# A change to a kernel

A Trainium2 kernel in raw Bass. Each change is traced through the code before it is run; then its result is given, and at the end why.

## The inputs

The reference program's inputs, by name, type and shape:

~~~text
L0_attn_hidden_states: float32 [2, 512, 256]
L0_attn_Wq: float32 [256, 256]
L0_attn_Wk: float32 [256, 64]
L0_attn_Wv: float32 [256, 64]
L0_attn_Wo: float32 [256, 256]
L0_ffn_w_gate_up: float32 [2048, 256]
L0_ffn_w_down: float32 [256, 1024]
L1_attn_W_in: float32 [768, 256]
L1_attn_b_in: float32 [768]
L1_attn_W_out: float32 [256, 256]
L1_attn_b_out: float32 [256]
L1_ffn_router_w: float32 [256, 8]
L1_ffn_gate_w: float32 [8, 256, 512]
L1_ffn_up_w: float32 [8, 256, 512]
L1_ffn_down_w: float32 [8, 512, 256]
~~~

## The kernel

This version passes the check below. Parts that the changes do not touch are left out, as marked.

~~~python
from contextlib import ExitStack
import numpy as np
import concourse.bass as bass
from concourse import mybir
ALU = mybir.AluOpType
ACT = mybir.ActivationFunctionType
F32 = mybir.dt.float32
BF16 = mybir.dt.bfloat16
F32R = mybir.dt.float32r
I32 = mybir.dt.int32
AX = mybir.AxisListType.X
P = 128
B, S, D = 2, 512, 256
TOK = B * S
NT = TOK // P
TB = S // P
KD = D // P
HEADS, KVH, HD = 16, 4, 16
GR = HEADS // KVH
QKH = HEADS + KVH
INTER = 1024
NI = INTER // P
E, EI = 8, 512
KE = EI // P
EW = 2 * KD * EI + KE * D
MT = TOK // P + E - 1
SLOTS = MT * P
SPLIT = 3
WARM_UP = 14
NSTACK = 6
KS = NSTACK * HD
KM = KS + SPLIT
RW = D + 4
TOKEN_COL, PROB_COL = D, D + 1
XR = TOK // P
FIRST_EXPERTS = 3
SURE = TOK // P
VW = 32
QK_AT = 8192 + 2048 + NI * S
WGU_AT = 4096
LN_EPS = 1e-5
UNITS = B * KVH
STEPS = UNITS * TB
ROT = D // 2
def const_columns():
    widths = [("ident", P), ("before", P), ("ones", P), ("cos0", TB * 8), ("sin0e", TB * 4), ("sin0o", TB * 4),
              ("cos1", TB * ROT), ("sin1e", TB * ROT // 2), ("sin1o", TB * ROT // 2),
              ("desc", E), ("full", NT), ("lower", E * E), ("tile_id", MT), ("token", NT)]
    at, out = 0, {}
    for name, w in widths:
        out[name] = (at, w)
        at += w
    return out, at
# ... lines 54 to 56 left out
    def put(name, a):
        lo, w = cols[name]
        c[:, lo:lo + w] = np.asarray(a, np.float32).reshape(-1, w) if np.asarray(a).size != w else np.ravel(a)
    def angles(dim):
        inv = (np.float32(1.0) / np.float32(10000.0) ** (np.arange(0, dim, 2, dtype=np.float32) / np.float32(dim)))
        pos = np.arange(S, dtype=np.float32)
        f = (pos[:, None] * inv[None, :]).astype(np.float32)
        return f.reshape(TB, P, dim // 2).transpose(1, 0, 2)
# ... lines 65 to 83 left out
def empty_row():
    r = np.zeros((P, RW), np.float32)
    r.view(np.int32)[:, TOKEN_COL] = TOK
    return r
SCORES_OF = ((0, 4), (4, 9), (9, 13), (13, 16))
SLACK, AHEAD = 5, 16
class Clock:
    PE = {"prob": .22, "score": .22, "values": .9, "stack_T": .45, "gate": .65, "up": .65, "down": .43, "heads_norm": .43, "max_rows": .22,
          "attn_T": .43, "wo": 1.7, "wo_half": 1.7, "rows_T": .43, "logits": 3.4}
    AFTER = .07
    ROWS_MOVED = 3.7
    def __init__(self):
        self.now = {"pe": 0., "act": 0., "dve": 0.}
        self.done = {}
    def needs(self, item):
        kind = item[0]
# ... lines 100 to 107 left out
        if kind in ("gate", "up", "down"):
            bank = {"gate": "bank6", "up": "bank7"}.get(kind, "bank" + str(6 + item[1] % 2))
            return [(bank,)] if item[2] == 0 else []
        if kind == "heads_norm":
# ... lines 112 to 114 left out
        if kind in ("stack_T", "attn_T", "wo", "rows_T", "logits"):
            return [("misc",)]
        return []
    def start(self, item):
        return max([self.now["pe"]] + [self.done.get(k, 0.) for k in self.needs(item)])
    def other(self, engine, time, what, since=0.):
        self.now[engine] = max(self.now[engine], since + self.AFTER) + time
        self.done[what] = self.now[engine] + self.AFTER
    def run(self, item):
        kind = item[0]
        if kind in self.PE:
# ... lines 126 to 145 left out
        elif kind in ("heads_norm", "wo"):
            self.other("dve", {"heads_norm": .8, "wo": 1.3}[kind], ("misc",), t)
        elif kind in ("stack_T", "attn_T", "rows_T", "logits"):
            self.other("act", {"stack_T": .9, "logits": .1}.get(kind, .48), ("misc",), t)
        elif kind == "round":
            self.other("act", .48, ("rounded",))
        elif kind == "norm_apply":
            self.other("act", 2., ("norm",))
        elif kind in ("slots", "norm_sums", "norm_root"):
            self.other("dve", {"slots": .55, "norm_sums": 1.2, "norm_root": .7}[kind], (kind,))
def attention_plan():
# ... lines 157 to 162 left out
    cost = {"gate": 3, "up": 3, "down": 2}
    total = sum(cost[f[0]] for f in fill)
    spent = 0
    after = {}
    def due(step, h, *stages):
        after.setdefault((step, h), []).extend(stages)
# ... lines 169 to 187 left out
    end = [("heads_out", UNITS - 1), qkv1[0], ("heads_norm", UNITS - 1), qkv1[1], ("routing_start",), ("attn_T", last, 1), qkv1[2],
           ("wo", last, 0), ("norm_sums", last, 0), ("wo", last, 1), ("norm_sums", last, 1),
           *[("norm_root", last, stage) for stage in range(4)], ("norm_apply", last), *qkv1[3:],
           ("rows_T", last, 0), ("rows_T", last, 1), ("rope1", 0), ("logits", last)]
    plan = []
    def early(n):
        nonlocal spent
        for _ in range(n):
            f = fill.pop(0)
            spent += cost[f[0]]
            plan.append(f)
# ... lines 199 to 206 left out
    plan += [("max_rows", 0)]
    early(4)
    start = spent
    clock = Clock()
    def put(item, pace):
        nonlocal spent
        while fill and (spent < pace - SLACK or spent < pace + AHEAD and clock.start(item) > clock.now["pe"] + 0.1
                        and clock.start(fill[0]) < clock.start(item) - 0.1):
            f = fill.pop(0)
            spent += cost[f[0]]
            clock.run(f)
            plan.append(f)
        clock.run(item)
        plan.append(item)
    for n in range(STEPS):
        u, t = divmod(n, TB)
        due_from, due_to = (16 * ((n + 1) // TB + 1) + m for m in SCORES_OF[(n + 1) % TB])
        scores = [("score", m) for m in range(due_from, due_to) if m < 16 * UNITS]
        if n == 0:
            scores = [("score", 16 + m) for m in range(SCORES_OF[1][1])]
        for hh in range(GR):
            pace = start + (total - start) * (GR * n + hh + 1) / (GR * STEPS)
            items = [("prob", n, hh)]
            if hh == 1 and n > 0:
                items.append(("values", n - 1))
            cut = -(-len(scores) // (GR - hh))
            items += scores[:cut]
            scores = scores[cut:]
            if u + 1 < UNITS and (t, hh) == (TB - 1, 0):
                items.append(("max_rows", u + 1))
            if u + 1 < UNITS and (t, hh) == (TB - 2, 2):
                items.append(("max_parts", u + 1))
            for item in items + after.pop((n, hh), []):
                put(item, pace)
    plan += fill
    fill = []
    plan += [("values", STEPS - 1)] + end
    assert not after
    assert not fill
    return plan
def side_work(i):
    return {0: [("q", 2)], 1: [("q", 3), ("norm", 1)], 2: [("sum", 1)], 3: [("branch", 2)], 4: [("branch", 3)]}.get(i, [])
def two_gated_blocks(nc, x_in, wqkv_in, wo_in, wgu_in, wdn_in, win_in, bin_in, wout_in, bout_in,
                     router_in, experts_in, const_in, empty_in, out):
    cols, cwidth = const_columns()
    plan = attention_plan()
    early_c = cols["cos1"][0]
    xs_dram = nc.dram_tensor("slot_rows", (SLOTS, RW), F32, kind="Internal").ap()
    y_dram = nc.dram_tensor("expert_results", (TOK, D), F32, kind="Internal").ap()
    with ExitStack() as ctx:
        def sb(name, shape, dt=F32):
            return ctx.enter_context(nc.sbuf_tensor(name, shape, dt))
        def sem(name):
            return ctx.enter_context(nc.semaphore(name))
        def two_views(name, shape, parts):
            with nc.sbuf_tensor(name, shape, F32) as whole:
                pass
            assert sum(words for words, _ in parts) == int(np.prod(shape[1:]))
            return [whole] + [sb(f"{name}_{n}", [P, words], dt) for n, (words, dt) in enumerate(parts)]
        x = sb("x", [P, NT, D])
        xn, x_high0, w_high_rest = two_views("xn", [P, NT, RW], [(TB * RW, F32R), (TB * RW, F32R)])
        xnT, x_low_words = two_views("xnT", [P, KD, TOK], [(KD * TOK, F32R)])
        gx = sb("gx", [P, NT, D])
        Wm, _, x_high1, _ = two_views("experts", [P, E * EW], [(QK_AT, F32), (KD * S, F32R), (E * EW - QK_AT - KD * S, F32)])
        Sa, _, w_low_words, _ = two_views("shared", [P, 10240], [(WGU_AT, F32), (2 * KD * INTER, F32R), (10240 - WGU_AT - 2 * KD * INTER, F32)])
        late, w_high_words = two_views("late_weights", [P, 3 * INTER], [(3 * INTER, F32R)])
        wl0 = sb("wl0", [P, 1280])
        win = late[:, 0:6 * D].rearrange("p (k n) -> p k n", k=KD)
        wout = late[:, 6 * D:8 * D].rearrange("p (k n) -> p k n", k=KD)
        bin_b = late[:, 8 * D:11 * D]
        bout_b = late[:, 11 * D:12 * D]
        router = sb("router", [P, KD, E])
        cst = sb("cst", [P, cwidth])
        identb = sb("identb", [P, P], BF16)
        tanh_g = sb("tanh_g", [P, 2, 512])
        gated = sb("gated", [P, 2, 512])
        xs = sb("xs", [P, 3, RW])
        xsT = sb("xsT", [P, 2, D])
        bn = sb("bn", [P, NT, 6])
        mv = sb("mv", [P, NT, 2])
        st1 = sb("st1", [P, 6, NT])
        small = sb("small", [P, 3, 80])
        smi = sb("smi", [P, NT], I32)
# ... lines 290 to 294 left out
        mparts = sb("mparts", [P, TB, SPLIT, GR], BF16)
        acol = sb("acol", [P, 4])
        def slot_row(i, lo=0, hi=RW):
            a = i % XR
            if a < 3:
                return xs[:, a, lo:hi]
            return late[:, (a - 3) * RW + lo:(a - 3) * RW + hi]
        def const(name):
            lo, w = cols[name]
            return cst[:, lo:lo + w]
        def before_tile(level, shift=0):
            at_ = 14 * E * level + (4 - shift) * E
            return tanh_g[:, 1, at_:at_ + NT * E + E]
        onehot = before_tile(0, -1)
        ident = const("ident")
        wqkv = wl0[:, 0:768].rearrange("p (k n) -> p k n", k=KD)
        wo = wl0[:, 768:1280].rearrange("p (k n) -> p k n", k=KD)
        at = [0]
        def in_experts(words):
            at[0] += words
            assert at[0] <= E * EW
            return Wm[:, at[0] - words:at[0]]
        qs = in_experts(8192).bitcast(BF16).rearrange("p (b h s) -> p b h s", b=B, h=HEADS)
        ks = in_experts(2048).bitcast(BF16).rearrange("p (b h s) -> p b h s", b=B, h=KVH)
        hT = in_experts(NI * S).rearrange("p (i s) -> p i s", i=NI)
        assert at[0] == QK_AT
        qk = in_experts(NT * QKH * HD).rearrange("p (j n) -> p j n", j=NT)
        vaug = in_experts(NT * KVH * VW).rearrange("p (j g c) -> p j g c", j=NT, g=KVH)
        an = in_experts(TB * D).rearrange("p (t n) -> p t n", t=TB)
        anT = in_experts(KD * S).rearrange("p (k s) -> p k s", k=KD)
        oTs = xs[:].rearrange("p a n -> p (a n)")[:, 0:S]
        mrow = in_experts(512).bitcast(BF16).rearrange("p (a s) -> p a s", a=2)
        late_expert = at[0] // EW
        stack_words = in_experts(TB * QKH * KS // 2)
        stack = stack_words.bitcast(BF16).rearrange("p (n c) -> p n c", c=KS)
        probs = Sa[:, 0:4096].rearrange("p (a h s) -> p a h s", a=2, h=GR)
        wgu = Sa[:, WGU_AT:WGU_AT + 2 * KD * INTER].rearrange("p (k n) -> p k n", k=KD)
        wdn = Sa[:, 8192:10240].rearrange("p (i n) -> p i n", i=NI)
        rot_a = gx[:, 0:5, :].rearrange("p a b -> p (a b)")
        qkv1 = (stack_words[:, 0:TB * 3 * D].rearrange("p (j n) -> p j n", j=TB), Sa[:, 0:TB * 3 * D].rearrange("p (j n) -> p j n", j=TB))
        kv = Sa[:, 6144:8192].rearrange("p (j n) -> p j n", j=NT)
        rope_t = Sa[:, 8192:10240]
        yg = Sa[:, 0:2048].rearrange("p (j n) -> p j n", j=NT)
        ya = Sa[:, 4096:6144].rearrange("p (j n) -> p j n", j=NT)
        hmT = Sa[:, 8192:9216].rearrange("p (a n) -> p a n", a=2)
        wsc = Sa[:, 9216:10240].rearrange("p (b k n) -> p b k n", b=B, k=KD)
        ysb = bin_b[:, 0:2 * D].rearrange("p (a n) -> p a n", a=2)
        ytanh = bin_b[:, 2 * D:3 * D]
        squares = wl0[:, 1024:1280]
        hm = wl0[:, 0:1024].rearrange("p (a n) -> p a n", a=2)
        def w_high(k, lo, hi):
            if (k, lo // INTER) == (KD - 1, 1):
                return w_high_rest[:, lo - INTER:hi - INTER]
            return w_high_words[:, 2 * INTER * k + lo:2 * INTER * k + hi]
        def w_low(k, lo, hi):
            return w_low_words[:, 2 * INTER * k + lo:2 * INTER * k + hi]
        def x_high(b, k):
            return (x_high1 if b else x_high0)[:, S * k:S * k + S]
        def x_low(b, k):
            return x_low_words[:, TOK * k + S * b:TOK * k + S * b + S]
        weight_pieces = [(k, INTER * half) for half in range(2) for k in range(KD)]
        ps = ctx.enter_context(nc.psum_tensor("ps", [P, 8, 512], F32))
        misc = ps[:, 5, :]
        miscb = misc.bitcast(BF16)
        x_in_s = [sem(f"x_loaded{b}") for b in range(B)]
        names = ("acol_psum acol_ready act_step attn_T_ready branch_free branch_psum branch_ready const_loaded "
                 "cos1 counts down_ready down_tanh dve_step e_down e_gate e_gated e_h e_tanh e_up end_free exp_done first_part "
                 "experts_here gate_free gate_ready heads_T heads_copied hmT_ready hm_T identb_ready ksum_sq "
                 "kv_ready kv_summed late_loaded layer1_loaded norm_ready qkv1_copied bias_added w_high_ready w_low_ready x_high_ready x_low_ready logits max_done misc_free mparts_ready mrow_psum  onehot "
                 "out_ready parts_done parts_in pool_step prob_ready product_done product_ready qT_psum qT_ready qk_copied qkv1_psum "
                 "qkv1_ready qkv_psum results_stored rope_q rows_T rows_norm scattered score_ready slots "
                 "slots_copied slots_emptied stack_T stack_copied stack_copied2 std_ready tanh_done tile_experts "
                 "up_free up_ready v_copied values_done vone wdn_loaded wgu_loaded wo_loaded wo_ready "
                 "wqkv_loaded wsc_ready x1_part xnT_psum xnT_ready xsT_ready xs_T y_half y_ready y_tanh ").split()
        s = {n: sem(n) for n in names}
        row_sem = [sem(f"max_rows_moved{a}") for a in range(2)]
        y_store = [sem(f"y_stored{a}") for a in range(2)]
        exp_loaded = [sem(f"expert{e}_in") for e in range(E)]
        x_sem = [sem(f"slot_rows_loaded{a}") for a in range(XR)]
        result_sem = [sem(f"results_loaded{q}") for q in range(NT // 2)]
        out_sem = [sem(f"out_stored{q}") for q in range(NT // 2)]
        block = ctx.enter_context(nc.Block())
        def score_at(m):
            u, r = divmod(m, 16)
            return u // KVH, u % KVH, r // TB, r % TB
        bank_use = {}
        uses = {6: 0, 7: 0}
        misc_use = {}
        end_bank = {("attn_T", B - 1, 1): 2, ("wo", B - 1, 0): 0, ("wo", B - 1, 1): 1, ("rows_T", B - 1, 0): 0, ("rows_T", B - 1, 1): 1,
                    ("logits", B - 1): 2}
        end_use = {it: n for n, it in enumerate(end_bank)}
        for it in plan:
            if it in end_bank:
                continue
            if it[0] in ("gate", "up") and it[2] == 0:
                b_ = 6 if it[0] == "gate" else 7
            elif it[0] == "down" and it[2] == 0:
                b_ = 6 + it[1] % 2
            elif it[0] in ("max_rows", "heads_norm", "attn_T", "wo", "rows_T", "logits") or it[:2] == ("stack_T", 1):
                misc_use[it] = len(misc_use)
                continue
            else:
                continue
            bank_use[it[:2]] = (b_, uses[b_])
            uses[b_] += 1
        def place(it):
            if it in end_bank:
                return ps[:, end_bank[it], :], s["end_free"], end_use[it] + 1
            return misc, s["misc_free"], misc_use[it] + 1
        branch_bank = (7, 6, 7, 7)
        q_bank = (0, 1, 7, 7)
        def biased(j):
            return j + 1 if j < 1 else j
        def qkv1_bank(j):
            lo = 6 if j % 2 == 0 else 3
            return ps[:, lo:lo + 2, :]
        free_sem = {6: s["gate_free"], 7: s["up_free"]}
        stack_order = [it[2] for it in plan if it[:2] == ("stack_T", 0)]
        stack_bank = (4, 5, 2, 3)
        def stacked(b, c, n):
            src = ps[0:KS, stack_bank[n % 4] if b == 0 else 5, :].bitcast(BF16)
            dst = qs[0:KS, b, 2 * c:2 * c + 2, :] if c < 8 else ks[0:KS, b, 2 * c - 16:2 * c - 14, :]
            return src, dst
        def tiles_from(eng, n_tiles, i, tile, drain):
            if i == MT:
                drain(i)
                return
            with eng.If(n_tiles > i):
                tile(i)
                tiles_from(eng, n_tiles, i + 1, tile, drain)
            with eng.Else():
                drain(i)
        def place_in_stack(a, h0=0, h1=QKH):
            return stack.rearrange("p (j h) c -> p j h c", j=TB)[:, :, h0:h1, HD * a:HD * a + HD]
        def prepare(b, stage, eng, ops, chain):
            rows = qk[:, TB * b:TB * b + TB, :].rearrange("p j (h c) -> p j h c", c=HD)
            heads = qk[:, TB * b:TB * b + TB, :].rearrange("p j (h c) -> p (j h) c", c=HD)
            rot = rows[:, :, :, 0:8]
            pair = rot.rearrange("p j h (r two) -> p j h r two", two=2)
            ta = rot_a[:, 0:TB * QKH * 8].rearrange("p (j h c) -> p j h c", j=TB, h=QKH)
            tb = rot_a[:, TB * QKH * 8:TB * QKH * 16].rearrange("p (j h c) -> p j h c", j=TB, h=QKH)
            tbp = tb.rearrange("p j h (r two) -> p j h r two", two=2)
            res = rot_a[:, 0:TB * QKH * HD].rearrange("p (n c) -> p n c", c=HD)
            res4 = res.rearrange("p (j h) c -> p j h c", j=TB)
            shape4 = [P, TB, QKH, 4]
            angle = lambda name, c, shape: const(name).rearrange("p (j o c) -> p j o c", j=TB, o=1).to_broadcast(shape)
            slot = place_in_stack
            if stage == 0:
                eng.wait_ge(s["qk_copied"], 2 * (b + 1))
                if b:
                    eng.wait_ge(s["parts_done"], b)
                    eng.wait_ge(s["const_loaded"], 16)
# ... lines 447 to 478 left out
        def key_norms(b, eng, ops, chain):
            eng.wait_ge(s["ksum_sq"], b + 1)
            chain(ops.tensor_scalar_max(st1[:, 0, TB * b:TB * b + TB], st1[:, 3, TB * b:TB * b + TB], 1e-24))
            for stage in range(4):
                inverse_root(TB * b, TB * b + TB, stage, ops, chain)
# ... lines 484 to 505 left out
            def expert_here(e):
                sp.wait_ge(exp_loaded[e], 16)
                sp.sem_inc(s["experts_here"], 1)
            def load_rows(i):
                sp.dma_start(slot_row(i), xs_dram[P * i:P * i + P, :]).then_inc(x_sem[i % XR], 16)
# ... lines 511 to 526 left out
            def reload_rows(i):
                if i + XR < MT:
                    sp.wait_ge(s["xs_T"], i + 1)
                    sp.wait_ge(y_store[i % 2], 16 * (i // 2 + 1))
                    load_rows(i + XR)
# ... lines 532 to 552 left out
            def lower_weights(piece):
                k, lo = weight_pieces[piece]
                pool.wait_ge(s["w_high_ready"], piece + 1)
                w = wgu[:, k, lo:lo + INTER]
                nc.gpsimd.tensor_tensor(w_low(k, lo, lo + INTER), w, w_high(k, lo, lo + INTER).bitcast(F32), ALU.subtract).then_inc(s["w_low_ready"], 1)
            def lower_rows(b):
                for k in range(KD):
                    pool.wait_ge(s["x_high_ready"], KD * b + k + 1)
                    pool.wait_ge(s["qkv_psum"], TB * (b + 1))
                    xk = xnT[:, k, S * b:S * b + S]
                    nc.gpsimd.tensor_tensor(x_low(b, k), xk, x_high(b, k).bitcast(F32), ALU.subtract).then_inc(s["x_low_ready"], 1)
# ... lines 564 to 569 left out
            def chain(ins):
                steps[0] += 1
                ins.then_inc(s["pool_step"], 1)
                pool.wait_ge(s["pool_step"], steps[0])
# ... lines 574 to 576 left out
            def key_times_value(b):
                pool.wait_ge(s["rope_q"], b + 1)
                nc.gpsimd.tensor_tensor(kv[:, TB * b:TB * b + TB, :], qkv1[b][:, :, D:2 * D], qkv1[b][:, :, 2 * D:3 * D], ALU.mult
                                        ).then_inc(s["kv_ready"], 1)
# ... lines 581 to 595 left out
            def store(i):
                pool.wait_ge(s["y_ready"], i + 1)
                nc.gpsimd.indirect_dma_start(
                    out=y_dram[:, :], out_offset=bass.IndirectOffsetOnAxis(ap=slot_row(i, TOKEN_COL, TOKEN_COL + 1).bitcast(I32), axis=0),
                    in_=ysb[:, i % 2, :], in_offset=None, bounds_check=TOK - 1, oob_is_err=False).then_inc(y_store[i % 2], 16)
            def all_stored(n):
                for a in range(2):
                    pool.wait_ge(y_store[a], 16 * ((n + 1 - a) // 2))
                pool.sem_inc(s["results_stored"], 1)
# ... lines 605 to 614 left out
        def _(act):
            steps = [0]
            def chain(ins):
                steps[0] += 1
                ins.then_inc(s["act_step"], 1)
                act.wait_ge(s["act_step"], steps[0])
            def apply_norm(b):
                act.wait_ge(s["std_ready"], B + b + 1)
                act.wait_ge(s["up_ready"], NI)
                for j in range(TB * b, TB * b + TB):
                    nc.scalar.activation(xn[:, j, 0:D], x[:, j, :], ACT.Identity, scale=st1[:, 4, j:j + 1], bias=st1[:, 5, j:j + 1]
                                         ).then_inc(s["rows_norm"], 1)
# ... lines 627 to 629 left out
            def projections(b):
                lo = 4 - 4 * b
                act.wait_ge(s["qkv_psum"], TB * (b + 1))
                for c in range(2):
                    nc.scalar.activation(qk[:, TB * b + 2 * c:TB * b + 2 * c + 2, :], ps[:, lo + 2 * c:lo + 2 * c + 2, 0:QKH * HD],
                                         ACT.Copy).then_inc(s["qk_copied"], 1)
                nc.scalar.activation(vaug[:, TB * b:TB * b + TB, :, 0:HD],
                                     ps[:, lo:lo + TB, QKH * HD:QKH * HD + KVH * HD].rearrange("p j (g c) -> p j g c", g=KVH),
                                     ACT.Copy).then_inc(s["v_copied"], 1)
            def round_weights(piece):
                k, lo = weight_pieces[piece]
                nc.scalar.activation(w_high(k, lo, lo + INTER), wgu[:, k, lo:lo + INTER], ACT.Copy).then_inc(s["w_high_ready"], 1)
            def round_rows(b, k):
                act.wait_ge(s["xnT_ready"], KD * (b + 1))
                nc.scalar.activation(x_high(b, k), xnT[:, k, S * b:S * b + S], ACT.Copy).then_inc(s["x_high_ready"], 1)
# ... lines 645 to 656 left out
            projections(1)
            def key_squares(b):
                for j in range(TB * b, TB * b + TB):
                    act.wait_ge(s["rope_q"], b + 1)
                    chain(nc.scalar.activation(squares, qkv1[b][:, j % TB, D:2 * D], ACT.Square, accum_out=st1[:, 2, j:j + 1]))
                nc.scalar.activation(st1[:, 3, TB * b:TB * b + TB], st1[:, 2, TB * b:TB * b + TB], ACT.Copy).then_inc(s["ksum_sq"], 1)
            for it in plan:
# ... lines 664 to 719 left out
                elif kind == "attn_T":
                    n = KD * it[1] + it[2]
                    act.wait_ge(s["attn_T_ready"], n + 1)
                    if it[1] > 0:
                        act.wait_ge(s["wo_ready"], TB // 2 * it[1])
                    bank, read, _ = place(it)
                    nc.scalar.activation(anT[:, it[2], :], bank, ACT.Copy).then_inc(read, 1)
            def q_copy(n):
                b, k = divmod(n, KD)
                act.wait_ge(s["qT_psum"], n + 1)
                nc.scalar.activation(xnT[:, k, S * b:S * b + S], ps[:, q_bank[n], :], ACT.Copy).then_inc(s["qT_ready"], 1)
            def xsT_copy(i):
                act.wait_ge(s["xs_T"], i + 1)
                if i >= 2:
                    act.wait_ge(s["e_up"], i - 1)
                nc.scalar.activation(xsT[:, i % 2, :], ps[:, 4, 0:D], ACT.Copy).then_inc(s["xsT_ready"], 1)
            def hmT_copy(i):
                act.wait_ge(s["hm_T"], i + 1)
                if i >= 2:
                    act.wait_ge(s["e_down"], i - 1)
                nc.scalar.activation(hmT[:, i % 2, :], ps[:, 5, :], ACT.Copy).then_inc(s["hmT_ready"], 1)
            def result_tanh(k):
                act.wait_ge(s["y_half"], k + 1)
                if k:
                    act.wait_ge(s["y_ready"], k)
                nc.scalar.activation(ytanh, ysb[:, k % 2, :], ACT.Tanh).then_inc(s["y_tanh"], 1)
            def tile(i):
                act.wait_ge(s["e_gate"], i + 1)
                if i >= 2:
                    act.wait_ge(s["e_h"], i - 1)
                nc.scalar.activation(tanh_g[:, i % 2, :], ps[:, i % 2, :], ACT.Tanh, scale=0.5).then_inc(s["e_tanh"], 1)
                if i:
                    hmT_copy(i - 1)
                if i + 1 < MT:
                    xsT_copy(i + 1)
                if i:
                    result_tanh(i - 1)
            def rest(i):
                hmT_copy(i - 1)
                result_tanh(i - 1)
            key_squares(0)
            q_copy(0)
            q_copy(1)
            xsT_copy(0)
            for i in range(SURE):
                tile(i)
                if i == 0:
                    key_squares(1)
                for kind, n in side_work(i):
                    if kind == "q":
                        q_copy(n)
            n_tiles = act.value_load(tiles_n[0:1, 0:1], min_val=SURE, max_val=MT)
            tiles_from(act, n_tiles, SURE, tile, rest)
        @block.vector
        def _(dve):
            steps = [0]
            def chain(ins):
                steps[0] += 1
                ins.then_inc(s["dve_step"], 1)
                dve.wait_ge(s["dve_step"], steps[0])
            def norm_sums(j0, j1):
                for j in range(j0, j1):
                    last = nc.vector.bn_stats(bn[:, j, :], x[:, j, :])
                chain(last)
                for j in range(j0, j1):
                    last = nc.vector.bn_aggr(mv[:, j, :], bn[:, j, :])
                chain(last)
            def norm_root(b, stage):
                j0, j1 = TB * b, TB * b + TB
                if stage == 0:
                    chain(nc.vector.tensor_scalar_add(st1[:, 0, j0:j1], mv[:, j0:j1, 1], LN_EPS))
                inverse_root(j0, j1, stage, nc.vector, chain)
                if stage == 3:
                    nc.vector.scalar_tensor_tensor(st1[:, 5, j0:j1], mv[:, j0:j1, 0], -1.0, st1[:, 4, j0:j1], ALU.mult, ALU.mult
                                                   ).then_inc(s["std_ready"], 1)
            def apply_norm(layer, b):
                dve.wait_ge(s["std_ready"], B * layer + b + 1)
                for j in range(TB * b, TB * b + TB):
                    nc.vector.tensor_scalar(xn[:, j, 0:D], x[:, j, :], st1[:, 4, j:j + 1], st1[:, 5, j:j + 1], ALU.mult, ALU.add
                                            ).then_inc(s["rows_norm"], 1)
            for b in range(B):
                dve.wait_ge(x_in_s[b], 16)
                norm_sums(TB * b, TB * b + TB)
                for stage in range(4):
                    norm_root(b, stage)
                apply_norm(0, b)
            dve.wait_ge(s["const_loaded"], 16)
            nc.vector.tensor_copy(identb[:], ident).then_inc(s["identb_ready"], 1)
            for k in range(KD):
                dve.wait_ge(s["xnT_psum"], KD + k + 1)
                nc.vector.tensor_copy(xnT[:, k, S:2 * S], ps[:, KD + k, :]).then_inc(s["xnT_ready"], 1)
            def qkv1_bias(j):
                dve.wait_ge(s["qkv1_psum"], j + 1)
                if j == 0:
                    dve.wait_ge(s["stack_T"], 10 * B)
                nc.vector.tensor_tensor(qkv1[j // TB][:, j % TB, :], qkv1_bank(j).rearrange("p a n -> p (a n)")[:, 0:3 * D], bin_b, ALU.add
                                        ).then_inc(s["qkv1_ready"], 1)
            def rope1(b):
                r2 = qkv1[b][:, :, 0:2 * D].rearrange("p j (q n) -> p j q n", q=2)
                rot = r2[:, :, :, 0:ROT]
                pair = rot.rearrange("p j q (r two) -> p j q r two", two=2)
                n_ = TB * 2 * ROT
                ta = rope_t[:, 0:n_].rearrange("p (j q n) -> p j q n", j=TB, q=2)
                tb = rope_t[:, n_:2 * n_].rearrange("p (j q n) -> p j q n", j=TB, q=2)
                tbp = tb.rearrange("p j q (r two) -> p j q r two", two=2)
                half = [P, TB, 2, ROT // 2]
                angle = lambda name, shape: const(name).rearrange("p (j o n) -> p j o n", j=TB, o=1).to_broadcast(shape)
                if b:
                    dve.wait_ge(s["rope_q"], b)
                dve.wait_ge(s["qkv1_ready"], biased(TB * b + TB - 1))
                dve.wait_ge(s["bias_added"], 1)
                nc.vector.tensor_tensor(ta, rot, angle("cos1", [P, TB, 2, ROT]), ALU.mult)
                nc.vector.tensor_tensor(tbp[:, :, :, :, 0], pair[:, :, :, :, 1], angle("sin1e", half), ALU.mult)
                chain(nc.vector.tensor_tensor(tbp[:, :, :, :, 1], pair[:, :, :, :, 0], angle("sin1o", half), ALU.mult))
                nc.vector.tensor_tensor(rot, ta, tb, ALU.add).then_inc(s["rope_q"], 1)
# ... lines 835 to 837 left out
            for it in plan:
# ... lines 839 to 932 left out
                elif kind == "qkv1" and it[2] == 2 and it[1] != 1:
                    qkv1_bias(it[1])
                elif kind == "rope1":
                    rope1(it[1])
                elif kind == "routing_start":
                    dve.wait_ge(s["late_loaded"], 32)
# ... lines 939 to 978 left out
            chain(nc.vector.tensor_tensor(l3, c3, base.rearrange("p (o e) -> p o e", o=1).to_broadcast([P, NT, E]), ALU.add))
            chain(nc.vector.tensor_tensor(l3, l3, oh3, ALU.mult))
            t8b = rsum[:, 0:NT]
            chain(nc.vector.tensor_reduce(t8b.rearrange("p (j o) -> p j o", o=1), l3, AX, ALU.add))
            nc.vector.tensor_copy(smi[:], t8b).then_inc(s["slots"], 1)
            te = tanh_g[:, 0, 0:MT * E].rearrange("p (i e) -> p i e", i=MT)
            tr = tanh_g[:, 0, 256:256 + MT]
            chain(nc.vector.tensor_tensor(te, const("tile_id").rearrange("p (i o) -> p i o", o=1).to_broadcast([P, MT, E]),
                                          end.rearrange("p (o e) -> p o e", o=1).to_broadcast([P, MT, E]), ALU.is_ge))
            chain(nc.vector.tensor_reduce(tr.rearrange("p (i o) -> p i o", o=1), te, AX, ALU.add))
            nc.vector.tensor_scalar_min(tile_e[:], tr, float(E - 1))
            nc.vector.tensor_copy(tiles_n[:], end[:, E - 1:E]).then_inc(s["tile_experts"], 1)
            def sum_tiles(b):
                dve.wait_ge(s["kv_ready"], b + 1)
                j0 = TB * b
                chain(nc.vector.tensor_scalar_mul(kv[:, j0, :], kv[:, j0, :], st1[:, 4, j0:j0 + 1]))
                for j in range(j0 + 1, j0 + TB):
                    ins = nc.vector.scalar_tensor_tensor(kv[:, j0, :], kv[:, j, :], st1[:, 4, j:j + 1], kv[:, j0, :], ALU.mult, ALU.add)
                    if j < j0 + TB - 1:
                        chain(ins)
                ins.then_inc(s["kv_summed"], 1)
            def scaled_output(b):
                dve.wait_ge(s["acol_psum"], b + 1)
                nc.vector.tensor_copy(acol[:, KD * b:KD * b + KD], ps[:, 7 if b else 5, 0:KD]).then_inc(s["acol_ready"], 1)
                dve.wait_ge(s["acol_ready"], b + 1)
                for k in range(KD):
                    nc.vector.tensor_scalar_mul(wsc[:, b, k, :], wout[:, k, :], acol[:, KD * b + k:KD * b + k + 1]).then_inc(s["wsc_ready"], 1)
            def branch(c):
                two = lambda a: a[:, 2 * c:2 * c + 2, 0:D]
                bank = ps[:, branch_bank[c], :].rearrange("p (j n) -> p j n", j=2)
                dve.wait_ge(s["branch_psum"], c + 1)
                nc.vector.tensor_tensor(two(gx), bank, bout_b.rearrange("p (o n) -> p o n", o=1).to_broadcast([P, 2, D]), ALU.add
                                        ).then_inc(s["branch_free"], 1)
                dve.wait_ge(s["branch_free"], c + 1)
                nc.vector.tensor_tensor(two(gx), two(gx), two(xn), ALU.add).then_inc(s["branch_ready"], 1)
            qkv1_bias(TB + 1)
            qkv1_bias(TB + 2)
            dve.wait_ge(s["norm_ready"], 1)
            sum_tiles(0)
            qkv1_bias(TB + 3)
            scaled_output(0)
            branch(0)
            branch(1)
            rope1(1)
            def result(k):
                dve.wait_ge(s["e_down"], k + 1)
                if k >= 2:
                    dve.wait_ge(y_store[k % 2], 16 * (k // 2))
                nc.vector.tensor_scalar_mul(ysb[:, k % 2, :], ps[:, 6, 0:D], slot_row(k, PROB_COL, PROB_COL + 1)).then_inc(s["y_half"], 1)
                dve.wait_ge(s["y_tanh"], k + 1)
                nc.vector.scalar_tensor_tensor(ysb[:, k % 2, :], ytanh, 1.0, ysb[:, k % 2, :], ALU.add, ALU.mult).then_inc(s["y_ready"], 1)
            def tile(i):
                dve.wait_ge(s["e_tanh"], i + 1)
                if i >= 2:
                    dve.wait_ge(s["hm_T"], i - 1)
                nc.vector.scalar_tensor_tensor(gated[:, i % 2, :], tanh_g[:, i % 2, :], 1.0, ps[:, i % 2, :], ALU.add, ALU.mult
                                               ).then_inc(s["e_gated"], 1)
                dve.wait_ge(s["e_gated"], i + 1)
                dve.wait_ge(s["e_up"], i + 1)
                nc.vector.tensor_tensor(hm[:, i % 2, :], gated[:, i % 2, :], ps[:, 2 + i % 2, :], ALU.mult).then_inc(s["e_h"], 1)
                if i:
                    result(i - 1)
            for i in range(SURE):
                tile(i)
                for kind, n in side_work(i):
                    if kind == "norm":
                        key_norms(n, dve, nc.vector, chain)
                        sum_tiles(n)
                    elif kind == "sum":
                        scaled_output(n)
                    elif kind == "branch":
                        branch(n)
            n_tiles = dve.value_load(tiles_n[0:1, 0:1], min_val=SURE, max_val=MT)
            tiles_from(dve, n_tiles, SURE, tile, lambda i: result(i - 1))
            def total(q):
                if q == NT // 2 - 1:
                    dve.wait_ge(s["product_ready"], 1)
                else:
                    dve.wait_ge(s["product_done"], q + 1)
                nc.vector.tensor_tensor(x[:, 2 * q:2 * q + 2, :], ya[:, 2 * q:2 * q + 2, :], x[:, 2 * q:2 * q + 2, :], ALU.add
                                        ).then_inc(s["out_ready"], 1)
            for q in range(NT // 2):
                if q < NT // 2 - 1:
                    dve.wait_ge(result_sem[q], 16)
                    nc.vector.tensor_tensor(ya[:, 2 * q:2 * q + 2, :], yg[:, 2 * q:2 * q + 2, :], gx[:, 2 * q:2 * q + 2, :], ALU.mult
# ... lines 1064 to 1068 left out
        def _(pe):
# ... lines 1070 to 1092 left out
            def misc_bank(it):
                if misc_use.get(it):
                    pe.wait_ge(s["misc_free"], misc_use[it])
            def wo_product(b, c, a, k, bank):
                at_ = P * (2 * c + a)
                return nc.tensor.matmul(bank[:, D * a:D * a + D], anT[:, k, at_:at_ + P], wo[:, k, :],
                                        start=k == 0 and a == 0, stop=k == KD - 1 and a == 1)
            def qkv(j, part):
                bank = qkv1_bank(j)
                if part:
                    pass
                elif j == 0:
                    pe.wait_ge(s["layer1_loaded"], 64)
                    for bk in (6, 7):
                        pe.wait_ge(free_sem[bk], uses[bk])
                elif j == 1:
                    pe.wait_ge(s["exp_done"], GR * STEPS)
                    pe.wait_ge(s["heads_copied"], UNITS)
                elif j == 3:
                    pe.wait_ge(s["qkv1_copied"], 1)
                else:
                    pe.wait_ge(s["qkv1_ready"], biased(j - 2))
                for lo, hi, a, k in (((0, 512, 0, 0),), ((0, 512, 0, 1),), ((512, 768, 1, 0), (512, 768, 1, 1)))[part]:
                    last = nc.tensor.matmul(bank[:, a, 0:hi - lo], xnT[:, k, P * j:P * j + P], win[:, k, lo:hi],
                                            start=k == 0, stop=k == KD - 1)
                if part == 2:
                    last.then_inc(s["qkv1_psum"], 1)
            for it in plan:
# ... lines 1121 to 1233 left out
                    for a in range(2):
                        for k in range(1 if b == B - 1 else 0, KD):
                            last = wo_product(b, c, a, k, place(it)[0])
                    last.then_inc(s["wo_ready"], 1)
                elif kind == "qkv1":
                    qkv(it[1], it[2])
                elif kind in ("gate", "up"):
                    _, c, k = it
                    b, i = divmod(c, NI)
                    bk, n = bank_use[(kind, c)]
                    if k == 0 and n:
                        pe.wait_ge(free_sem[bk], n)
                    half = int(kind == "up")
                    if c == 0:
                        pe.wait_ge(s["w_low_ready"], weight_pieces.index((k, INTER * half)) + 1)
                    if i == 0:
                        pe.wait_ge(s["x_low_ready"], KD * b + k + 1)
                    col = P * i + INTER * half
                    w_parts = [w_high(k, col, col + P), w_low(k, col, col + P)]
                    x_parts = [x_high(b, k), x_low(b, k)]
                    for n_, (w_, x_) in enumerate(((0, 0), (0, 1), (1, 0))):
                        ins = nc.tensor.matmul(ps[:, bk, :], w_parts[w_], x_parts[x_], start=k == 0 and n_ == 0, stop=k == KD - 1 and n_ == 2)
                    if k == KD - 1:
                        ins.then_inc(s[kind + "_ready"], 1)
                elif kind == "down":
                    _, j, i = it
                    bk, n = bank_use[("down", j)]
                    if i == 0:
                        pe.wait_ge(free_sem[bk], n)
                        if j == 0:
                            pe.wait_ge(s["wdn_loaded"], 16)
                    if j % TB == 0:
                        pe.wait_ge(s["up_free"], bank_use[("up", NI * (j // TB) + i)][1] + 1)
                    ins = nc.tensor.matmul(ps[:, bk, 0:D], hT[:, i, P * (j % TB):P * (j % TB) + P], wdn[:, i, :],
                                           start=i == 0, stop=i == NI - 1)
                    if i == NI - 1:
                        ins.then_inc(s["down_ready"], 1)
            def whole_qkv(j):
                for part in range(3):
                    qkv(j, part)
            whole_qkv(TB)
            whole_qkv(TB + 1)
            pe.wait_ge(s["onehot"], 1)
            nc.tensor.matmul(ps[:, 5, 0:NT * E + E], const("before"), onehot, start=True, stop=False)
            nc.tensor.matmul(ps[:, 5, 0:NT * E + E], const("ones"), before_tile(3), start=False, stop=True).then_inc(s["counts"], 1)
            whole_qkv(TB + 2)
            def rows_T(i):
                pe.wait_ge(x_sem[i % XR], 16 * (i // XR + 1))
                if i:
                    pe.wait_ge(s["xsT_ready"], i)
                for k in range(KD):
                    last = nc.tensor.transpose(ps[:, 4, P * k:P * k + P], slot_row(i, P * k, P * k + P), ident)
                last.then_inc(s["xs_T"], 1)
            def hidden_T(i):
                pe.wait_ge(s["e_h"], i + 1)
                if i:
                    pe.wait_ge(s["hmT_ready"], i)
                for k in range(KE):
                    last = nc.tensor.transpose(ps[:, 5, P * k:P * k + P], hm[:, i % 2, P * k:P * k + P], ident)
                last.then_inc(s["hm_T"], 1)
            def down(i):
                pe.wait_ge(s["hmT_ready"], i + 1)
                if i:
                    pe.wait_ge(s["y_half"], i)
                else:
                    pe.wait_ge(s["branch_free"], 2)
                for k in range(KE):
                    last = nc.tensor.matmul(ps[:, 6, 0:D], hmT[:, i % 2, P * k:P * k + P],
                                            Wm[:, bass.ds(base[i] + 2 * KD * EI + D * k, D)], start=k == 0, stop=k == KE - 1)
                last.then_inc(s["e_down"], 1)
            base = {}
            def tile(i):
                chosen = pe.value_load(tile_e[0:1, i:i + 1], min_val=0, max_val=E - 1)
                pe.wait_ge(s["experts_here"], chosen + 1)
                base[i] = chosen * EW
                pe.wait_ge(s["xsT_ready"], i + 1)
                if i >= 2:
                    pe.wait_ge(s["e_gated"], i - 1)
                for k in range(KD):
                    last = nc.tensor.matmul(ps[:, i % 2, :], xsT[:, i % 2, P * k:P * k + P], Wm[:, bass.ds(base[i] + EI * k, EI)],
                                            start=k == 0, stop=k == KD - 1)
                last.then_inc(s["e_gate"], 1)
                if i:
                    hidden_T(i - 1)
                if i >= 2:
                    pe.wait_ge(s["e_h"], i - 1)
                for k in range(KD):
                    last = nc.tensor.matmul(ps[:, 2 + i % 2, :], xsT[:, i % 2, P * k:P * k + P], Wm[:, bass.ds(base[i] + EI * (KD + k), EI)],
                                            start=k == 0, stop=k == KD - 1)
                last.then_inc(s["e_up"], 1)
                if i + 1 < MT:
                    rows_T(i + 1)
                if i:
                    down(i - 1)
            def q_T(n):
                b, k = divmod(n, KD)
                pe.wait_ge(s["rope_q"], b + 1)
                if n == KD:
                    pe.wait_ge(s["branch_free"], 1)
                elif n > KD:
                    pe.wait_ge(s["qT_ready"], n)
                for t in range(TB):
                    last = nc.tensor.transpose(ps[:, q_bank[n], P * t:P * t + P], qkv1[b][:, t, P * k:P * k + P], ident)
                last.then_inc(s["qT_psum"], 1)
            def token_sum(b):
                if b:
                    pe.wait_ge(s["qT_ready"], B * KD)
                pe.wait_ge(s["kv_summed"], b + 1)
                for k in range(KD):
                    last = nc.tensor.matmul(ps[:, 7 if b else 5, k:k + 1], kv[:, TB * b, P * k:P * k + P], const("ones")[:, 0:1],
                                            start=True, stop=True)
                last.then_inc(s["acol_psum"], 1)
            def branch(c):
                pe.wait_ge(s["wsc_ready"], KD * (2 * c // TB + 1))
                pe.wait_ge(s["qT_ready"], KD * (2 * c // TB + 1))
                if c >= 2:
                    pe.wait_ge(s["branch_free"], c)
                for a in range(2):
                    j = 2 * c + a
                    for k in range(KD):
                        last = nc.tensor.matmul(ps[:, branch_bank[c], D * a:D * a + D], xnT[:, k, P * j:P * j + P], wsc[:, j // TB, k, :],
                                                start=k == 0, stop=k == KD - 1)
                last.then_inc(s["branch_psum"], 1)
            q_T(0)
            q_T(1)
            whole_qkv(TB + 3)
            token_sum(0)
            pe.wait_ge(s["qkv1_ready"], biased(NT - 2))
            branch(0)
            branch(1)
            pe.wait_ge(s["qkv1_ready"], biased(NT - 1))
            pe.wait_ge(s["qT_ready"], KD)
            pe.wait_ge(s["slots"], 1)
            rows_T(0)
            pe.wait_ge(s["tile_experts"], 1)
            for i in range(SURE):
                tile(i)
                for kind, n in side_work(i):
                    if kind == "q":
                        q_T(n)
                    elif kind == "sum":
                        token_sum(n)
                    elif kind == "branch":
                        branch(n)
            n_tiles = pe.value_load(tiles_n[0:1, 0:1], min_val=SURE, max_val=MT)
            def rest(i):
                hidden_T(i - 1)
                down(i - 1)
            tiles_from(pe, n_tiles, SURE, tile, rest)
def kernel(**inputs):
    import concourse.bacc as bacc
    from concourse.bass_utils import run_bass_kernel_spmd
    def deep(w):
        w = np.asarray(w)
        return np.ascontiguousarray(w.reshape(w.shape[0] // P, P, w.shape[1]).transpose(1, 0, 2))
    a = {k: np.asarray(v) for k, v in inputs.items()}
    g, u, d = a["L1_ffn_gate_w"], a["L1_ffn_up_w"], a["L1_ffn_down_w"]
    experts = np.stack([np.concatenate([deep(w[e]).reshape(P, -1) for w in (g, u, d)], axis=1) for e in range(E)])
    arrays = {
        "x": deep(a["L0_attn_hidden_states"].reshape(TOK, D)),
        "wqkv": deep(np.concatenate([a["L0_attn_Wq"], a["L0_attn_Wk"], a["L0_attn_Wv"]], axis=1)),
        "wo": deep(a["L0_attn_Wo"]),
        "wgu": deep(a["L0_ffn_w_gate_up"].T),
        "wdn": deep(a["L0_ffn_w_down"].T),
        "win": deep(a["L1_attn_W_in"].T),
        "b_in": a["L1_attn_b_in"],
        "wout": deep(a["L1_attn_W_out"].T),
        "b_out": a["L1_attn_b_out"],
        "router": deep(a["L1_ffn_router_w"]),
        "experts": experts,
        "const": constants(),
        "empty": empty_row(),
    }
    nc = bacc.Bacc("TRN2", target_bir_lowering=False, num_devices=1)
    args = [nc.dram_tensor(f"in_{n}", v.shape, mybir.dt.from_np(v.dtype), kind="ExternalInput").ap() for n, v in arrays.items()]
    out = nc.dram_tensor("out_x", (P, NT, D), F32, kind="ExternalOutput").ap()
    two_gated_blocks(nc, *args, out)
    r = run_bass_kernel_spmd(nc, [{f"in_{n}": v for n, v in arrays.items()}], core_ids=[0])
    y = r.results[0]["out_x"]
    return np.ascontiguousarray(y.transpose(1, 0, 2)).reshape(B, S, D)
~~~

## The check

Each version is built for the chip and then run in the instruction-level simulator with its race detector on. The run must end, and the outputs must be finite and agree with the reference within bounds. A version can fail by a data race, a semaphore race, a deadlock, NaN or inf, wrong values, a read of memory that it has not written, or a refusal by the build. The simulator fills memory that was never written with NaN and refuses most reads of bytes that still belong to an earlier tile. The race detector takes semaphore waits and drains, with what follows from them, as order. Queue order serves between TensorE's matmuls and transposes, except in the row-tile case below; on another engine it does not order a compute instruction's write after an earlier compute instruction's read, whatever the distance. It also counts as data races, when nothing orders them, two engines on one PSUM bank and 32-partition quadrant, reads included; two matmuls from different row tiles of one tiling mode into one bank and quadrant; and two Pool instructions in which different Q7 cores both read or both write the same 16 partitions, the cores being counted from each operand's start partition. A wait on an engine's compute instruction covers its earlier compute instructions. Most reads of SBUF or PSUM bytes last written under another tensor's name are refused, padding included.

## Change 1, to the kernel above

~~~diff
--- before.py
+++ after.py
@@ -245,7 +245,7 @@
     assert not fill
     return plan
 def side_work(i):
-    return {0: [("q", 2)], 1: [("q", 3), ("norm", 1)], 2: [("sum", 1)], 3: [("branch", 2)], 4: [("branch", 3)]}.get(i, [])
+    return {0: [("norm", 1)], 1: [("sum", 1)], 2: [("branch", 2)], 3: [("branch", 3)]}.get(i, [])
 def two_gated_blocks(nc, x_in, wqkv_in, wo_in, wgu_in, wdn_in, win_in, bin_in, wout_in, bout_in,
                      router_in, experts_in, const_in, empty_in, out):
     cols, cwidth = const_columns()
@@ -402,7 +402,7 @@
                 return ps[:, end_bank[it], :], s["end_free"], end_use[it] + 1
             return misc, s["misc_free"], misc_use[it] + 1
         branch_bank = (7, 6, 7, 7)
-        q_bank = (0, 1, 7, 7)
+        q_bank = (0, 1, 2, 5)
         def biased(j):
             return j + 1 if j < 1 else j
         def qkv1_bank(j):
@@ -758,16 +758,12 @@
                 hmT_copy(i - 1)
                 result_tanh(i - 1)
             key_squares(0)
-            q_copy(0)
-            q_copy(1)
+            for n in range(B * KD):
+                q_copy(n)
             xsT_copy(0)
+            key_squares(1)
             for i in range(SURE):
                 tile(i)
-                if i == 0:
-                    key_squares(1)
-                for kind, n in side_work(i):
-                    if kind == "q":
-                        q_copy(n)
             n_tiles = act.value_load(tiles_n[0:1, 0:1], min_val=SURE, max_val=MT)
             tiles_from(act, n_tiles, SURE, tile, rest)
         @block.vector
@@ -1017,9 +1013,9 @@
             sum_tiles(0)
             qkv1_bias(TB + 3)
             scaled_output(0)
+            rope1(1)
             branch(0)
             branch(1)
-            rope1(1)
             def result(k):
                 dve.wait_ge(s["e_down"], k + 1)
                 if k >= 2:
@@ -1272,10 +1268,10 @@
                 for part in range(3):
                     qkv(j, part)
             whole_qkv(TB)
-            whole_qkv(TB + 1)
             pe.wait_ge(s["onehot"], 1)
             nc.tensor.matmul(ps[:, 5, 0:NT * E + E], const("before"), onehot, start=True, stop=False)
             nc.tensor.matmul(ps[:, 5, 0:NT * E + E], const("ones"), before_tile(3), start=False, stop=True).then_inc(s["counts"], 1)
+            whole_qkv(TB + 1)
             whole_qkv(TB + 2)
             def rows_T(i):
                 pe.wait_ge(x_sem[i % XR], 16 * (i // XR + 1))
@@ -1328,16 +1324,14 @@
             def q_T(n):
                 b, k = divmod(n, KD)
                 pe.wait_ge(s["rope_q"], b + 1)
-                if n == KD:
-                    pe.wait_ge(s["branch_free"], 1)
-                elif n > KD:
-                    pe.wait_ge(s["qT_ready"], n)
+                if n == B * KD - 1:
+                    pe.wait_ge(s["acol_ready"], 1)
                 for t in range(TB):
                     last = nc.tensor.transpose(ps[:, q_bank[n], P * t:P * t + P], qkv1[b][:, t, P * k:P * k + P], ident)
                 last.then_inc(s["qT_psum"], 1)
             def token_sum(b):
                 if b:
-                    pe.wait_ge(s["qT_ready"], B * KD)
+                    pe.wait_ge(s["branch_free"], 1)
                 pe.wait_ge(s["kv_summed"], b + 1)
                 for k in range(KD):
                     last = nc.tensor.matmul(ps[:, 7 if b else 5, k:k + 1], kv[:, TB * b, P * k:P * k + P], const("ones")[:, 0:1],
@@ -1361,17 +1355,17 @@
             pe.wait_ge(s["qkv1_ready"], biased(NT - 2))
             branch(0)
             branch(1)
+            q_T(2)
+            q_T(3)
             pe.wait_ge(s["qkv1_ready"], biased(NT - 1))
-            pe.wait_ge(s["qT_ready"], KD)
+            pe.wait_ge(s["qT_ready"], B * KD)
             pe.wait_ge(s["slots"], 1)
             rows_T(0)
             pe.wait_ge(s["tile_experts"], 1)
             for i in range(SURE):
                 tile(i)
                 for kind, n in side_work(i):
-                    if kind == "q":
-                        q_T(n)
-                    elif kind == "sum":
+                    if kind == "sum":
                         token_sum(n)
                     elif kind == "branch":
                         branch(n)
~~~

### Trace

1. The hunks in diff order.
 - `side_work`: both `("q", ·)` items are removed; norm, sum and branch items each move one tile earlier.
 - `q_bank`: from (0, 1, 7, 7) to (0, 1, 2, 5), so PSUM banks 2 and 5 now carry q transposes.
 - ACT: `q_copy(0..3)` in a row, then `xsT_copy(0)`, then `key_squares(1)`, all before the tile loop.
 - DVE: `rope1(1)` moves from after `branch(1)` to directly after `scaled_output(0)`. It touches `qkv1[1]`, `rope_t` and `rope_q`.
 - PE: the counts matmuls (bank 5) move before `whole_qkv(TB + 1)` (banks 3, 4).
 - `q_T`: the `branch_free` and `qT_ready` waits are replaced by `acol_ready >= 1` for n = 3. `token_sum(1)` waits `branch_free >= 1` in place of `qT_ready >= 4`.
 - PE: `q_T(2)`, `q_T(3)` follow `branch(1)`; the wait before `rows_T(0)` becomes `qT_ready >= 4`.

2. Side work, looked at by hand. DVE after tile 0 runs `key_norms(1)`, which waits `ksum_sq >= 2`, and then `sum_tiles(1)`, which waits `kv_ready >= 2`. ACT issues `key_squares(1)` before its first tile, after `rope_q >= 2`, so `ksum_sq` reaches 2. The Pool instruction for `kv_ready` needs only `rope_q >= b + 1` in the printed function; its call site is left out. After tile 1, PE runs `token_sum(1)` on `kv_summed >= 2`, and DVE runs `scaled_output(1)` on `acol_psum >= 2`. After tile 2, PE runs `branch(2)` with `wsc_ready >= 4`. Each waits on something issued earlier in the other queue, so no cycle appears here.

3. Bank 2 for `q_T(2)`. The last earlier user is `("logits", B - 1): 2` from `end_bank`. Is its reader finished? PE passes `pe.wait_ge(s["qT_ready"], KD * (2 * c // TB + 1))` = 2 in `branch(0)`, and the ACT `q_copy(1)` behind that comes after everything ACT did for the plan. A DVE reader in the routing is covered by `rope_q >= 2`, since `rope1(1)` follows the routing on DVE. The next writer of bank 2 is the up product of tile 0, which stands behind `pe.wait_ge(s["qT_ready"], B * KD)`, thus after `q_copy(2)`. Bank 2 is ordered.

4. Bank 5 for `q_T(3)`. Before it stand the counts and `token_sum(0)`. `token_sum(0)` needs `kv_summed >= 1`, which DVE raises after the routing that reads the counts. `q_T(3)` needs `acol_ready >= 1`, raised by the `tensor_copy` that reads `ps[:, 5, 0:KD]`. The next writer is `hidden_T(0)` in tile 1, past `qT_ready >= 4`. That settles bank 5.

5. Bank 7 for `token_sum(1)`. The previous content is `branch(0)` (`branch_bank[0]` = 7). DVE's add out of it raises `branch_free` to 1, and that is the value awaited. `branch(2)` then needs `wsc_ready >= 4`, behind DVE's copy out of bank 7. Nothing is open here.

6. The counts move. PE waits `onehot` after `whole_qkv(4)`. `whole_qkv(5)` writes banks 3 and 4 under `qkv1_ready >= biased(3)` = 3, already given by the plan's biases 0, 2, 3. The code between `onehot` and the slots on DVE is partly left out, but DVE issues `qkv1_bias(TB + 1)` only after `tiles_n`, so delaying `whole_qkv(5)` cannot block the printed routing.

7. Deadlock over `rope1(1)`: it needs `rope_q >= 1`, `qkv1_ready >= biased(7)` = 7 and `bias_added >= 1`. `qkv1_bias(TB + 3)` is two calls earlier on the same queue, and PE's `whole_qkv(7)` comes before `token_sum(0)`. `q_T(2)` then gets `rope_q >= 2`, and ACT's `q_copy(2)` gets `qT_psum >= 3`. No hang.

8. Memory of the moved `rope1(1)`. It writes `ta` and `tb`:
 `ta = rope_t[:, 0:n_]`, `tb = rope_t[:, n_:2 * n_]`, with `n_ = TB * 2 * ROT` = 4 · 2 · 128 = 1024. `rope_t = Sa[:, 8192:10240]`, so `ta` is Sa words 8192 to 9216 and `tb` is words 9216 to 10240. Which other name lies there? `wsc = Sa[:, 9216:10240]`, viewed `(b k n)`: `wsc[:, 0]` is words 9216 to 9728 and `wsc[:, 1]` words 9728 to 10240. The two names share exactly `tb`'s bytes.

9. Does anything separate the uses? DVE now runs `scaled_output(0)`, which fills `wsc[:, 0, k, :]` and raises `wsc_ready` to 2, then `rope1(1)`, whose two `sin1` products fill all 1024 words of `tb`, then `branch(0)`. PE reads `wsc[:, j // TB, k, :]` as the moving operand in `branch(0)` and `branch(1)`, j = 0..3, so `wsc[:, 0]`, after `wsc_ready >= 2`. Formerly `rope1(1)` stood after DVE's `branch(0)` and `branch(1)`, where `dve.wait_ge(s["branch_psum"], c + 1)` reached 2 and proved that PE had finished those reads. Now the waits met before the `tb` write are `rope_q >= 1`, `qkv1_ready >= 7` and `bias_added >= 1`.

10. Could one of those three imply PE's `branch(1)`? `rope_q = 1` comes from DVE's `rope1(0)`; `qkv1_ready = 7` comes from DVE's bias of tile 7, whose PE matmul precedes `token_sum(0)` in PE's queue; `bias_added` concerns tile 1 of the first batch. All precede PE's `branch(0)`. In the other direction, PE's branch matmuls wait on `wsc_ready`, `qT_ready` and `qkv1_ready >= 6`, none of which follows the `tb` write. The engines run in parallel and synchronise only through semaphores, as the Trainium skill's "Trainium Architecture — The Big Picture" says, and it calls unsynchronised access to the same memory a hazard. So the DVE write of words 9216 to 9728 and the PE reads of the same words are unordered in both directions.

11. The remaining places. `ta` (8192 to 9216) overlaps `hmT`, whose first ACT write is in tile 1, after `qT_ready` 4 and hence after `rope_q` 2; harmless. `squares` (words 1024 to 1280 of `wl0`) does not meet `hm` (0 to 1024), so the earlier `key_squares(1)` does no harm.

12. Weighing. The one fault is `rope1(1)` overwriting `wsc[:, 0]` through `tb` while PE's `branch(0)` and `branch(1)` may still read it. It is unordered on every schedule, and if the DVE write wins, batch 0's branch values are wrong also. The race is met first. The forecast is a data race on Sa words 9216 to 9728.

Verdict before the run: it fails with a data race (chance of passing: 3 in 100).

### Result

The version failed with a data race.

~~~text
RaceCondition: Single-core race (core 0)
WRITE(shared) without proper synchronization with prior op WRITE(shared) which is DVE instruction #394, but this WRITE is only synchronized with DVE instructions through #393.
Prior Instruction I-2032 : DVE TensorScalarPtr wait:S[acol_ready]>=1 out=[dt.float32@shared_set+9216:[[10240, 128], [1, 256]]] in=[dt.float32@late_weights_set+1536:[[3072, 128], [1, 256]], dt.float32@acol_set:[[4, 128], [1, 1]]] op0=AluOpType.mult reverse0=False op1=AluOpType.bypass reverse1=False apply_transpose=False is_tensor_scalar_addr=False is_scalar_tensor_tensor=False is_tensor_tensor_scan=False negate_second_output=False  update:S[wsc_ready]++1
Current Instruction I-2038 : DVE TensorTensor out=[dt.float32@shared_set+9216:[[10240, 128], [2, 512]]] in=[dt.float32@shared_set+1:[[10240, 128], [768, 4], [256, 2], [2, 64]], dt.float32@cst_set+960:[[1575, 128], [64, 4], [0, 2], [1, 64]]] op=AluOpType.mult 
~~~

## Trying a fix

Steps 8 to 10 name the overlap at word 9216. The message meets its write-write side: I-2038, `tb`'s first product, follows I-2032 into `wsc[:, 0]` without `wsc_ready`. Moving `rope1(1)` set it off. A repair can finish `tb`'s use before `wsc` is filled, keeping the rotation early.

~~~diff
--- before.py
+++ after.py
@@ -1013,6 +1013,7 @@
             sum_tiles(0)
             qkv1_bias(TB + 3)
+            rope1(1)
+            dve.wait_ge(s["rope_q"], 2)
             scaled_output(0)
-            rope1(1)
             branch(0)
             branch(1)
~~~

`rope_q >= 2` completes the add that reads `tb`, so `wsc[:, 0]` is written afterwards and PE's branch reads follow `wsc_ready`. `rope1(1)` needs only `rope_q` 1, `qkv1_ready` 7 and `bias_added`, none behind `scaled_output(0)`, so no cycle appears. The remaining risk is left out: Pool must issue `key_times_value(1)` before `store(0)`, since `sum_tiles(1)` now precedes `result(0)`. That order is likely, so a pass is expected. Chance of passing: 85 in 100.

The patched version passed the check.

The pass confirms that the patch cures the fault: `tb` is written and read before `wsc[:, 0]` is filled. It also clears, for the check, the doubt about Pool's left-out order, which the forecast guessed at; the patched version was not run on a chip. Given up is the change's place for `rope1(1)` behind `scaled_output(0)`, and with it the chance for PE's `branch(0)` and `branch(1)` to overlap the rotation.

## Why change 1 failed

For the check, two DVE writes of the same words need a semaphore wait or a drain between them. The message shows that the checker does not take DVE's queue order as ordering them.

In the passing kernel `branch(0)` and `branch(1)` stood in between. Their `branch_psum` waits follow PE's `wsc_ready` wait, so they ordered the `wsc` writes as well as PE's reads before `tb`.

A chip can be harmed (not run): PE's `branch(0)` and `branch(1)` may read `wsc[:, 0]` after DVE has overwritten it. Between the two DVE writes alone, harm is less clear.

The trace in hindsight. The forecast before the run was right. Steps 8 to 10 decided it: the shared words 9216 to 10240 and the missing `branch_psum` waits.

Step 12 is false in "The one fault is `rope1(1)` overwriting `wsc[:, 0]` through `tb` while PE's `branch(0)` and `branch(1)` may still read it": DVE's own `wsc` write and `tb` write are unordered too, and that pair is what the message reports. The PE pair is real by the code but was not reported.

Step 7's `bias_added` and the routing in steps 3, 4 and 6 rest on left-out lines. The patched version's pass settles for the check the doubts over banks 2, 5 and 7 and the waits.

To carry over. When a call moves ahead of waits, list every buffer view it writes, find every name on the same words, and test each read and write of them that must come earlier, on the same engine or another, for a wait or a drain that covers it. Between TensorE instructions queue order serves, except across row tiles.
